# A change to a kernel

A Trainium2 kernel in Tile. Each change is traced through the code before it is run; then its result is given, and at the end why.

## The inputs

From the reference program:

~~~python
kernel_name = 'mk_conv_seq_d4_conv_nchw512_2cd87b'
~~~

The reference program's inputs, by name, type and shape:

~~~text
x: float32 [4, 512, 32, 32]
L0_conv_Wp: float32 [1536, 512]
L0_conv_bp: float32 [1536]
L0_conv_Wo: float32 [512, 512]
L0_conv_bo: float32 [512]
L1_conv_wq: float32 [64, 512]
L1_conv_bq: float32 [64]
L1_conv_wk: float32 [64, 512]
L1_conv_bk: float32 [64]
L1_conv_wv: float32 [512, 512]
L1_conv_bv: float32 [512]
L1_conv_gamma: float32 [1]
L2_conv_norm_w: float32 [512]
L2_conv_w_qkv: float32 [1536, 512]
L2_conv_b_qkv: float32 [1536]
L2_conv_w_proj: float32 [512, 512]
L2_conv_b_proj: float32 [512]
L3_conv_norm_w: float32 [512]
L3_conv_norm_b: float32 [512]
L3_conv_qkv_w: float32 [1536, 512]
L3_conv_qkv_b: float32 [1536]
L3_conv_proj_w: float32 [512, 512]
L3_conv_proj_b: float32 [512]
~~~

## The kernel

This version passes the check below.

~~~python
from contextlib import ExitStack
import numpy as np
import concourse.bacc as bacc
import concourse.bass as bass
import concourse.tile as tile
from concourse import mybir
from concourse._compat import with_exitstack
from concourse.bass_utils import run_bass_kernel_spmd
from concourse.masks import make_identity
F32 = mybir.dt.float32
AF = mybir.ActivationFunctionType
ALU = mybir.AluOpType
AX = mybir.AxisListType
P = 128
B = 4
C = 512
S = 1024
NC = C // P
NT = S // P
TB = 512
NTB = S // TB
QT = TB // P
M = 64
GROUP = 16
COLS = [
    ("bqkv0", 12),
    ("bo0", 4),
    ("nw2", 4),
    ("bqkv2", 12),
    ("bo2", 4),
    ("nw3", 4),
    ("nb3", 4),
    ("bqkv3", 12),
    ("bo3", 4),
]
COL = {}
for _name, _n in COLS:
    COL[_name] = sum(n for _, n in COLS[: len(COL)])
NCOLS = sum(n for _, n in COLS)
@with_exitstack
def conv_seq(ctx: ExitStack, tc: tile.TileContext, d: dict, out: bass.AP):
    nc = tc.nc
    const = ctx.enter_context(tc.tile_pool(name="const", bufs=1))
    xpool = ctx.enter_context(tc.tile_pool(name="xpool", bufs=1))
    wpool = ctx.enter_context(tc.tile_pool(name="wpool", bufs=1))
    work = ctx.enter_context(tc.tile_pool(name="work", bufs=1))
    small = ctx.enter_context(tc.tile_pool(name="small", bufs=4))
    PSUM = bass.MemoryType.PSUM
    ps_acc = ctx.enter_context(tc.tile_pool(name="ps_acc", bufs=2, space=PSUM))
    ps_sc = ctx.enter_context(tc.tile_pool(name="ps_sc", bufs=2, space=PSUM))
    ps_tr = ctx.enter_context(tc.tile_pool(name="ps_tr", bufs=2, space=PSUM))
    def acc_tile():
        return ps_acc.tile([P, TB], F32, tag="acc", name="acc")
    def load_wqkv(src, split=False):
        t = wpool.tile([P, NC, 3 * C], F32, tag="wqkv", name="wqkv")
        v = src.rearrange("(c p) o -> p c o", p=P)
        if split:
            return t, v
        nc.sync.dma_start(t, v)
        return t
    def load_wo(src):
        t = wpool.tile([P, NC, C], F32, tag="wo", name="wo")
        nc.sync.dma_start(t, src.rearrange("(c p) o -> p c o", p=P))
        return t
    xs = [xpool.tile([P, NC, S], F32, tag=f"x{b}", name=f"x{b}") for b in range(B)]
    xin = d["x"].rearrange("b (c p) s -> b p c s", p=P)
    xout = out.rearrange("b (c p) s -> b p c s", p=P)
    cols = const.tile([P, NCOLS], F32, name="cols")
    nc.sync.dma_start(cols, d["cols"])
    wqkv, wview = load_wqkv(d["wqkv0"], split=True)
    for c in range(NC):
        nc.sync.dma_start(xs[0][:, c, :], xin[0, :, c, :])
        nc.sync.dma_start(wqkv[:, c, :], wview[:, c, :])
    wo = load_wo(d["wo0"])
    for b in range(1, B):
        nc.sync.dma_start(xs[b], xin[b])
    wqk1 = work.tile([P, NC, 2 * M], F32, tag="xn", bufs=2, name="wqk1")
    nc.sync.dma_start(wqk1, d["wqk1"].rearrange("(c p) o -> p c o", p=P))
    wv1 = work.tile([P, NC, C], F32, tag="xn", bufs=2, name="wv1")
    nc.sync.dma_start(wv1, d["wv1"].rearrange("(c p) o -> p c o", p=P))
    bq1 = const.tile([M, 1], F32, name="bq1")
    nc.sync.dma_start(bq1, d["bq1"])
    bk1 = const.tile([P, M], F32, name="bk1")
    nc.sync.dma_start(bk1, d["bk1"].partition_broadcast(P))
    gamma = const.tile([P, 1], F32, name="gamma")
    nc.sync.dma_start(gamma, d["gamma"].partition_broadcast(P))
    ident = const.tile([P, P], F32, name="ident")
    make_identity(nc, ident)
    ones = const.tile([P, P], F32, name="ones")
    nc.vector.memset(ones, 1.0)
    eps = const.tile([P, 1], F32, name="eps")
    nc.vector.memset(eps, 1e-5)
    gmat = const.tile([P, P // GROUP, GROUP], F32, name="gmat")
    nc.vector.memset(gmat, 1.0 / GROUP)
    nc.gpsimd.affine_select(
        out=gmat, in_=gmat, pattern=[[-GROUP, P // GROUP], [0, GROUP]],
        compare_op=ALU.is_ge, fill=0.0, base=0, channel_multiplier=1,
    )
    nc.gpsimd.affine_select(
        out=gmat, in_=gmat, pattern=[[GROUP, P // GROUP], [0, GROUP]],
        compare_op=ALU.is_ge, fill=0.0, base=GROUP - 1, channel_multiplier=-1,
    )
    def col(name, c, p0=0, p1=P):
        return cols[p0:p1, COL[name] + c : COL[name] + c + 1]
    def project_qkv(wqkv, bias, scale, src):
        q = work.tile([P, NC, S], F32, tag="q", name="q")
        k = work.tile([P, NC, S], F32, tag="k", name="k")
        v = work.tile([P, NT, C], F32, tag="v", name="v")
        for tb in range(NTB):
            xb = src(tb)
            for o in range(2 * NC):
                ps = acc_tile()
                for c in range(NC):
                    nc.tensor.matmul(
                        ps, lhsT=wqkv[:, c, bass.ts(o, P)], rhs=xb[:, c, :],
                        start=(c == 0), stop=(c == NC - 1),
                    )
                if o < NC:
                    nc.vector.tensor_scalar(
                        q[:, o, bass.ts(tb, TB)], ps, col(bias, o), scale, ALU.add, ALU.mult
                    )
                else:
                    nc.scalar.activation(
                        k[:, o - NC, bass.ts(tb, TB)], ps, AF.Identity, bias=col(bias, o)
                    )
            for t in range(QT):
                ps = acc_tile()
                for c in range(NC):
                    nc.tensor.matmul(
                        ps, lhsT=xb[:, c, bass.ts(t, P)], rhs=wqkv[:, c, 2 * C : 3 * C],
                        start=(c == 0), stop=(c == NC - 1),
                    )
                if t % 2:
                    nc.scalar.copy(v[:, tb * QT + t, :], ps)
                else:
                    nc.vector.tensor_copy(v[:, tb * QT + t, :], ps)
        return q, k, v
    def attention(b, q, k, v, heads, bias, wo, bo, hooks, last):
        hd = C // heads
        nk = max(1, hd // P)
        x = xs[b]
        items = [(qb, h, t) for qb in range(NTB) for h in range(heads) for t in range(QT)]
        probs, pts, ots = {}, {}, {}
        def head_rows(h):
            if hd >= P:
                return [h * nk + i for i in range(nk)], 0, P
            per = P // hd
            return [h // per], (h % per) * hd, (h % per + 1) * hd
        def scores(i):
            qb, h, t = items[i]
            chunks, p0, p1 = head_rows(h)
            ps = ps_sc.tile([P, S], F32, tag="sc", name="sc")
            for half in range(NTB):
                for n, c in enumerate(chunks):
                    nc.tensor.matmul(
                        ps[:, bass.ts(half, TB)],
                        lhsT=q[p0:p1, c, bass.ts(qb * QT + t, P)],
                        rhs=k[p0:p1, c, bass.ts(half, TB)],
                        start=(n == 0), stop=(n == len(chunks) - 1),
                    )
            nmax = small.tile([P, 1], F32, tag="nmax", name="nmax")
            nc.vector.tensor_reduce(nmax, ps, AX.X, ALU.max, negate=True)
            pr = work.tile([P, S], F32, tag="pr", bufs=2, name="pr")
            rs = small.tile([P, 1], F32, tag="rs", name="rs")
            nc.scalar.activation(pr, ps, AF.Exp, bias=nmax, accum_out=rs)
            ri = small.tile([P, 1], F32, tag="ri", name="ri")
            nc.vector.reciprocal(ri, rs)
            nc.vector.tensor_scalar(pr, pr, ri, None, ALU.mult)
            probs[i] = pr
        def transposes(i):
            qb, h, t = items[i]
            if t == 0:
                pts[qb, h] = [
                    work.tile([P, NT // 2, TB], F32, tag="pt", bufs=3, name="pt") for _ in range(2)
                ]
            pr = probs.pop(i)
            for half in range(2):
                ps = ps_tr.tile([P, NT // 2, P], F32, tag="tr", name="tr")
                for j in range(NT // 2):
                    nc.tensor.transpose(ps[:, j, :], pr[:, bass.ts(half * (NT // 2) + j, P)], ident)
                dst = pts[qb, h][half][:, :, bass.ts(t, P)]
                if half:
                    nc.scalar.copy(dst, ps)
                else:
                    nc.vector.tensor_copy(dst, ps)
        def values(qb, h):
            pt = pts.pop((qb, h))
            if h == 0:
                ots[qb] = work.tile([P, NC, TB], F32, tag="ot", name="ot")
            chunks, p0, p1 = head_rows(h)
            for c in chunks:
                ps = acc_tile()
                for j in range(NT):
                    nc.tensor.matmul(
                        ps[p0:p1, :],
                        lhsT=v[:, j, c * P + p0 : c * P + p1],
                        rhs=pt[j // (NT // 2)][:, j % (NT // 2), :],
                        start=(j == 0), stop=(j == NT - 1),
                    )
                nc.scalar.activation(
                    ots[qb][p0:p1, c, :], ps[p0:p1, :], AF.Identity,
                    bias=col(bias, 2 * NC + c, p0, p1),
                )
        def project_out(qb):
            ot = ots.pop(qb)
            for o in range(NC):
                ps = acc_tile()
                for c in range(NC):
                    nc.tensor.matmul(
                        ps, lhsT=wo[:, c, bass.ts(o, P)], rhs=ot[:, c, :],
                        start=(c == 0), stop=(c == NC - 1),
                    )
                xv = x[:, o, bass.ts(qb, TB)]
                nc.vector.scalar_tensor_tensor(xv, ps, col(bo, o), xv, ALU.add, ALU.add)
                if last:
                    nc.sync.dma_start(xout[b, :, o, bass.ts(qb, TB)], xv)
        n, due = len(items), {}
        i = 0
        while i < n + 2 or due:
            if i < n:
                scores(i)
            if 0 <= i - 2 < n:
                transposes(i - 2)
                qb, h, t = items[i - 2]
                if t == QT - 1:
                    due.setdefault(i + 1, []).append((values, (qb, h)))
                    if h == heads - 1:
                        due.setdefault(i + 2, []).append((project_out, (qb,)))
            for f, args in due.pop(i, []):
                f(*args)
            if i in hooks:
                hooks[i]()
            i += 1
    def attention_layer(wqkv, wo, bias, bo, heads, norm=None, after_qkv=None, last=False):
        scale = float(C // heads) ** -0.5
        steps = NTB * heads * QT
        ready = {}
        def normed(b, tb):
            ready[b, tb] = norm(b, tb)
        if norm is not None:
            for tb in range(NTB):
                normed(0, tb)
        for b in range(B):
            if norm is None:
                src = lambda tb: xs[b][:, :, bass.ts(tb, TB)]
            else:
                src = lambda tb: ready.pop((b, tb))
            q, k, v = project_qkv(wqkv, bias, scale, src)
            hooks = {}
            if norm is not None and b + 1 < B:
                for tb in range(NTB):
                    hooks[steps // 2 + tb * steps // 4] = lambda tb=tb: normed(b + 1, tb)
            if b == B - 1 and after_qkv is not None:
                after_qkv()
            attention(b, q, k, v, heads, bias, wo, bo, hooks, last)
    attention_layer(wqkv, wo, "bqkv0", "bo0", heads=8)
    wqkv = load_wqkv(d["wqkv2"])
    wo = load_wo(d["wo2"])
    bv1 = work.tile([P, C], F32, tag="pr", bufs=2, name="bv1")
    nc.sync.dma_start(bv1, d["bv1"].partition_broadcast(P))
    def softplus(z, e, u, l):
        nc.vector.scalar_tensor_tensor(e, z, -1.0, z, ALU.mult, ALU.min)
        nc.scalar.activation(e, e, AF.Exp)
        nc.vector.tensor_scalar(u, e, 1.0, None, ALU.add)
        nc.scalar.activation(l, u, AF.Ln)
        nc.vector.scalar_tensor_tensor(u, u, 1.0, e, ALU.subtract, ALU.subtract)
        nc.vector.tensor_tensor(l, l, u, ALU.subtract)
        nc.vector.scalar_tensor_tensor(z, z, 0.0, l, ALU.max, ALU.add)
    def linear_attention(b):
        x = xs[b]
        qbuf = work.tile([P, NC, S], F32, tag="q", name="qbuf")
        qf = qbuf[:M, 0, :]
        for tb in range(NTB):
            ps = acc_tile()
            for c in range(NC):
                nc.tensor.matmul(
                    ps[:M, :], lhsT=wqk1[:, c, 0:M], rhs=x[:, c, bass.ts(tb, TB)],
                    start=(c == 0), stop=(c == NC - 1),
                )
            nc.scalar.activation(qf[:, bass.ts(tb, TB)], ps[:M, :], AF.Identity, bias=bq1)
        softplus(qf, qbuf[:M, 1, :], qbuf[:M, 2, :], qbuf[:M, 3, :])
        kbuf = work.tile([P, 4, NT, M], F32, tag="k", name="kbuf")
        kf = kbuf[:, 0]
        ps = acc_tile()
        for t in range(NT):
            for c in range(NC):
                nc.tensor.matmul(
                    ps[:, bass.ts(t, M)], lhsT=x[:, c, bass.ts(t, P)], rhs=wqk1[:, c, M : 2 * M],
                    start=(c == 0), stop=(c == NC - 1),
                )
        for t in range(NT):
            nc.vector.tensor_tensor(kf[:, t, :], ps[:, bass.ts(t, M)], bk1, ALU.add)
        softplus(kf, kbuf[:, 1], kbuf[:, 2], kbuf[:, 3])
        v = work.tile([P, NT, C], F32, tag="v", name="v1")
        for t in range(NT):
            ps = acc_tile()
            for c in range(NC):
                nc.tensor.matmul(
                    ps, lhsT=x[:, c, bass.ts(t, P)], rhs=wv1[:, c, :],
                    start=(c == 0), stop=(c == NC - 1),
                )
            nc.vector.tensor_tensor(v[:, t, :], ps, bv1, ALU.add)
        gate = small.tile([P, NC], F32, tag="gate", name="gate")
        gsum = small.tile([P, NC], F32, tag="gsum", name="gsum")
        nc.vector.tensor_reduce(gate, x, AX.X, ALU.max)
        nc.vector.tensor_reduce(gsum, x, AX.X, ALU.add)
        nc.vector.scalar_tensor_tensor(gate, gsum, 1.0 / S, gate, ALU.mult, ALU.add)
        nc.vector.tensor_scalar(gate, gate, gamma, None, ALU.mult)
        kv = work.tile([M, C], F32, tag="pt", bufs=3, name="kv")
        ps = acc_tile()
        for t in range(NT):
            nc.tensor.matmul(
                ps[:M, :], lhsT=kf[:, t, :], rhs=v[:, t, :], start=(t == 0), stop=(t == NT - 1)
            )
        nc.scalar.copy(kv, ps[:M, :])
        ksum = small.tile([M, M], F32, tag="ksum", bufs=2, name="ksum")
        ps = acc_tile()
        for t in range(NT):
            nc.tensor.matmul(
                ps[:M, :M], lhsT=kf[:, t, :], rhs=ones[:, :M], start=(t == 0), stop=(t == NT - 1)
            )
        nc.vector.tensor_scalar(ksum, ps[:M, :M], 1e-6, None, ALU.add)
        for tb in range(NTB):
            qv = qf[:, bass.ts(tb, TB)]
            ps = acc_tile()
            nc.tensor.matmul(ps[:M, :], lhsT=ksum, rhs=qv, start=True, stop=True)
            rd = work.tile([M, TB], F32, tag="pt", bufs=3, name="rd")
            nc.vector.reciprocal(rd, ps[:M, :])
            nc.vector.tensor_tensor(qv, qv, rd, ALU.mult)
            for o in range(NC):
                ps = acc_tile()
                nc.tensor.matmul(ps, lhsT=kv[:, bass.ts(o, P)], rhs=qv, start=True, stop=True)
                xv = x[:, o, bass.ts(tb, TB)]
                nc.vector.scalar_tensor_tensor(
                    xv, ps, gate[:, o : o + 1], xv, ALU.mult, ALU.add
                )
    for b in range(B):
        linear_attention(b)
    def layer_norm(b, tb):
        x = xs[b][:, :, bass.ts(tb, TB)]
        xn = work.tile([P, NC, TB], F32, tag="xn", bufs=2, name="ln")
        mean = acc_tile()
        for c in range(NC):
            nc.tensor.matmul(mean, lhsT=ones, rhs=x[:, c, :], start=(c == 0), stop=(c == NC - 1))
        for c in range(NC):
            nc.vector.scalar_tensor_tensor(
                xn[:, c, :], mean, -1.0 / C, x[:, c, :], ALU.mult, ALU.add
            )
        var = acc_tile()
        for c in range(NC):
            sq = work.tile([P, TB], F32, tag="sq", bufs=2, name="sq")
            nc.scalar.activation(sq, xn[:, c, :], AF.Square)
            nc.tensor.matmul(var, lhsT=ones, rhs=sq, start=(c == 0), stop=(c == NC - 1))
        rstd = work.tile([P, TB], F32, tag="sq", bufs=2, name="rstd")
        nc.scalar.activation(rstd, var, AF.Sqrt, bias=eps, scale=1.0 / C)
        nc.vector.reciprocal(rstd, rstd)
        for c in range(NC):
            nc.vector.scalar_tensor_tensor(
                xn[:, c, :], xn[:, c, :], col("nw2", c), rstd, ALU.mult, ALU.mult
            )
        return xn
    wqkv3 = []
    attention_layer(
        wqkv, wo, "bqkv2", "bo2", heads=1, norm=layer_norm,
        after_qkv=lambda: wqkv3.append(load_wqkv(d["wqkv3"])),
    )
    affine = {}
    def group_norm(b, tb):
        x = xs[b]
        if tb == 0:
            stats = small.tile([P, NC, NTB, nc.vector.BN_STATS_DIM], F32, tag="st", bufs=1, name="st")
            mv = small.tile([P, NC, 2], F32, tag="mv", bufs=1, name="mv")
            for c in range(NC):
                for t in range(NTB):
                    nc.vector.bn_stats(stats[:, c, t, :], x[:, c, bass.ts(t, TB)])
                nc.vector.bn_aggr(mv[:, c, :], stats[:, c, :, :].rearrange("p t s -> p (t s)"))
            g = gmat.rearrange("p a b -> p (a b)")
            ps = acc_tile()
            nc.tensor.matmul(
                ps[:, : 2 * NC], lhsT=g, rhs=mv.rearrange("p c s -> p (c s)"), start=True, stop=True
            )
            gs = small.tile([P, NC, 2], F32, tag="gs", bufs=1, name="gs")
            nc.vector.tensor_copy(gs.rearrange("p c s -> p (c s)"), ps[:, : 2 * NC])
            gm, gv = gs[:, :, 0], gs[:, :, 1]
            dm = small.tile([P, NC], F32, tag="dm", bufs=1, name="dm")
            nc.vector.tensor_tensor(dm, mv[:, :, 0], gm, ALU.subtract)
            nc.vector.tensor_tensor(dm, dm, dm, ALU.mult)
            ps = acc_tile()
            nc.tensor.matmul(ps[:, :NC], lhsT=g, rhs=dm, start=True, stop=True)
            a = small.tile([P, NC], F32, tag="ga", bufs=2, name="ga")
            sh = small.tile([P, NC], F32, tag="gb", bufs=2, name="gb")
            nc.vector.tensor_tensor(a, ps[:, :NC], gv, ALU.add)
            nc.scalar.activation(a, a, AF.Sqrt, bias=eps)
            nc.vector.reciprocal(a, a)
            nc.vector.tensor_tensor(a, a, cols[:, COL["nw3"] : COL["nw3"] + NC], ALU.mult)
            nc.vector.tensor_tensor(sh, gm, a, ALU.mult)
            nc.vector.tensor_tensor(sh, cols[:, COL["nb3"] : COL["nb3"] + NC], sh, ALU.subtract)
            affine[b] = a, sh
        a, sh = affine[b]
        xn = work.tile([P, NC, TB], F32, tag="xn", bufs=2, name="gn")
        for c in range(NC):
            nc.vector.tensor_scalar(
                xn[:, c, :], x[:, c, bass.ts(tb, TB)], a[:, c : c + 1], sh[:, c : c + 1],
                ALU.mult, ALU.add,
            )
        return xn
    wo = load_wo(d["wo3"])
    attention_layer(wqkv3[0], wo, "bqkv3", "bo3", heads=4, norm=group_norm, last=True)
def kernel(**inputs):
    f = {n: np.asarray(a) for n, a in inputs.items()}
    t = lambda a: np.ascontiguousarray(a.T)
    by_part = lambda a: a.reshape(8, 3, 64, -1).transpose(1, 0, 2, 3).reshape(1536, -1)
    vectors = [
        by_part(f["L0_conv_bp"]).ravel(),
        f["L0_conv_bo"],
        f["L2_conv_norm_w"],
        f["L2_conv_b_qkv"],
        f["L2_conv_b_proj"],
        f["L3_conv_norm_w"],
        f["L3_conv_norm_b"],
        f["L3_conv_qkv_b"],
        f["L3_conv_proj_b"],
    ]
    arrays = {
        "x": np.ascontiguousarray(f["x"].reshape(B, C, S)),
        "cols": t(np.concatenate(vectors).reshape(NCOLS, P)),
        "wqkv0": t(by_part(f["L0_conv_Wp"])),
        "wo0": t(f["L0_conv_Wo"]),
        "wqk1": t(np.concatenate([f["L1_conv_wq"], f["L1_conv_wk"]])),
        "wv1": t(f["L1_conv_wv"]),
        "bq1": np.ascontiguousarray(f["L1_conv_bq"].reshape(M, 1)),
        "bk1": np.ascontiguousarray(f["L1_conv_bk"]),
        "bv1": np.ascontiguousarray(f["L1_conv_bv"]),
        "gamma": np.ascontiguousarray(f["L1_conv_gamma"]),
        "wqkv2": t(f["L2_conv_w_qkv"]),
        "wo2": t(f["L2_conv_w_proj"]),
        "wqkv3": t(f["L3_conv_qkv_w"]),
        "wo3": t(f["L3_conv_proj_w"]),
    }
    nc = bacc.Bacc("TRN2", target_bir_lowering=False, num_devices=1)
    d = {
        n: nc.dram_tensor(f"in_{n}", a.shape, mybir.dt.from_np(a.dtype), kind="ExternalInput").ap()
        for n, a in arrays.items()
    }
    out = nc.dram_tensor("out_0", (B, C, S), F32, kind="ExternalOutput").ap()
    with tile.TileContext(nc) as tc:
        conv_seq(tc, d, out)
    r = run_bass_kernel_spmd(nc, [{f"in_{n}": a for n, a in arrays.items()}], core_ids=[0])
    return np.asarray(r.results[0]["out_0"]).reshape(B, C, 32, 32)
~~~

## The check

Each version is built for the chip and then run in the instruction-level simulator with its race detector on. The run must end, and the outputs must be finite and agree with the reference within bounds. A version can fail by a data race, a semaphore race, a deadlock, NaN or inf, wrong values, a read of memory that it has not written, or a refusal by the build. The simulator fills memory that was never written with NaN and refuses most reads of bytes that still belong to an earlier tile. Tile gives a tile its slot at its first write; tiles of one tag take their slots in the order in which the code first writes them, while other ready work may be reordered; a deadlock over slots is found when the kernel is built.

## Change 1, to the kernel above

~~~diff
--- before.py
+++ after.py
@@ -22,6 +22,7 @@
 QT = TB // P
 M = 64
 GROUP = 16
+LIMIT = 1e18
 COLS = [
     ("bqkv0", 12),
     ("bo0", 4),
@@ -38,7 +39,7 @@
     COL[_name] = sum(n for _, n in COLS[: len(COL)])
 NCOLS = sum(n for _, n in COLS)
 @with_exitstack
-def conv_seq(ctx: ExitStack, tc: tile.TileContext, d: dict, out: bass.AP):
+def general_path(ctx: ExitStack, tc: tile.TileContext, d: dict, out: bass.AP):
     nc = tc.nc
     const = ctx.enter_context(tc.tile_pool(name="const", bufs=1))
     xpool = ctx.enter_context(tc.tile_pool(name="xpool", bufs=1))
@@ -406,6 +407,416 @@
         return xn
     wo = load_wo(d["wo3"])
     attention_layer(wqkv3[0], wo, "bqkv3", "bo3", heads=4, norm=group_norm, last=True)
+@with_exitstack
+def plain_path(ctx: ExitStack, tc: tile.TileContext, d: dict, out: bass.AP, count):
+    nc = tc.nc
+    const = ctx.enter_context(tc.tile_pool(name="const", bufs=1))
+    xpool = ctx.enter_context(tc.tile_pool(name="xpool", bufs=1))
+    wpool = ctx.enter_context(tc.tile_pool(name="wpool", bufs=1))
+    work = ctx.enter_context(tc.tile_pool(name="work", bufs=1))
+    small = ctx.enter_context(tc.tile_pool(name="small", bufs=4))
+    PSUM = bass.MemoryType.PSUM
+    ps_acc = ctx.enter_context(tc.tile_pool(name="ps_acc", bufs=4, space=PSUM))
+    ps_sc = ctx.enter_context(tc.tile_pool(name="ps_sc", bufs=2, space=PSUM))
+    def acc_tile():
+        return ps_acc.tile([P, TB], F32, tag="acc", name="acc")
+    def load_wqkv(src, split=False):
+        t = wpool.tile([P, NC, 3 * C], F32, tag="wqkv", name="wqkv")
+        v = src.rearrange("(c p) o -> p c o", p=P)
+        if split:
+            return t, v
+        nc.sync.dma_start(t, v)
+        return t
+    def load_wo(src):
+        t = wpool.tile([P, NC, C], F32, tag="wo", name="wo")
+        nc.sync.dma_start(t, src.rearrange("(c p) o -> p c o", p=P))
+        return t
+    def load_bv(src):
+        t = wpool.tile([P, C], F32, tag="bv", name="bv")
+        nc.sync.dma_start(t, src.partition_broadcast(P))
+        return t
+    xs = [xpool.tile([P, NC, S], F32, tag=f"x{b}", name=f"x{b}") for b in range(B)]
+    xin = d["x"].rearrange("b (c p) s -> b p c s", p=P)
+    xout = out.rearrange("b (c p) s -> b p c s", p=P)
+    cols = const.tile([P, NCOLS], F32, name="cols")
+    nc.sync.dma_start(cols, d["cols"])
+    wqkv, wview = load_wqkv(d["wqkv0"], split=True)
+    for c in range(NC):
+        nc.sync.dma_start(xs[0][:, c, :], xin[0, :, c, :])
+        nc.sync.dma_start(wqkv[:, c, :], wview[:, c, :])
+    bv = load_bv(d["bv0"])
+    wo = load_wo(d["wo0"])
+    for b in range(1, B):
+        nc.sync.dma_start(xs[b], xin[b])
+    wqk1 = work.tile([P, NC, 2 * M], F32, tag="xn", bufs=2, name="wqk1")
+    nc.sync.dma_start(wqk1, d["wqk1"].rearrange("(c p) o -> p c o", p=P))
+    wv1 = work.tile([P, NC, C], F32, tag="xn", bufs=2, name="wv1")
+    nc.sync.dma_start(wv1, d["wv1"].rearrange("(c p) o -> p c o", p=P))
+    bq1 = const.tile([M, 1], F32, name="bq1")
+    nc.sync.dma_start(bq1, d["bq1"])
+    bk1 = const.tile([P, M], F32, name="bk1")
+    nc.sync.dma_start(bk1, d["bk1"].partition_broadcast(P))
+    gamma = const.tile([P, 1], F32, name="gamma")
+    nc.sync.dma_start(gamma, d["gamma"].partition_broadcast(P))
+    ones = const.tile([P, P], F32, name="ones")
+    nc.vector.memset(ones, 1.0)
+    eps = const.tile([P, 1], F32, name="eps")
+    nc.vector.memset(eps, 1e-5)
+    top = const.tile([P, TB], F32, name="top")
+    nc.vector.memset(top, 0.0)
+    gmat = const.tile([P, P // GROUP, GROUP], F32, name="gmat")
+    nc.vector.memset(gmat, 1.0 / GROUP)
+    nc.gpsimd.affine_select(
+        out=gmat, in_=gmat, pattern=[[-GROUP, P // GROUP], [0, GROUP]],
+        compare_op=ALU.is_ge, fill=0.0, base=0, channel_multiplier=1,
+    )
+    nc.gpsimd.affine_select(
+        out=gmat, in_=gmat, pattern=[[GROUP, P // GROUP], [0, GROUP]],
+        compare_op=ALU.is_ge, fill=0.0, base=GROUP - 1, channel_multiplier=-1,
+    )
+    def col(name, c, p0=0, p1=P):
+        return cols[p0:p1, COL[name] + c : COL[name] + c + 1]
+    later = []
+    def tick():
+        for item in later:
+            item[0] -= 1
+        while later and later[0][0] <= 0:
+            later.pop(0)[1]()
+    def project_qkv(wqkv, bv, bias, scale, src):
+        q = work.tile([P, NC, S], F32, tag="q", name="q")
+        k = work.tile([P, NC, S], F32, tag="k", name="k")
+        v = work.tile([P, NT, C], F32, tag="v", name="v")
+        for tb in range(NTB):
+            xb = src(tb)
+            for o in range(2 * NC):
+                ps = acc_tile()
+                for c in range(NC):
+                    nc.tensor.matmul(
+                        ps, lhsT=wqkv[:, c, bass.ts(o, P)], rhs=xb[:, c, :],
+                        start=(c == 0), stop=(c == NC - 1),
+                    )
+                if o < NC:
+                    nc.vector.tensor_scalar(
+                        q[:, o, bass.ts(tb, TB)], ps, col(bias, o), scale, ALU.add, ALU.mult
+                    )
+                else:
+                    nc.scalar.activation(
+                        k[:, o - NC, bass.ts(tb, TB)], ps, AF.Identity, bias=col(bias, o)
+                    )
+                tick()
+            for t in range(QT):
+                ps = acc_tile()
+                for c in range(NC):
+                    nc.tensor.matmul(
+                        ps, lhsT=xb[:, c, bass.ts(t, P)], rhs=wqkv[:, c, 2 * C : 3 * C],
+                        start=(c == 0), stop=(c == NC - 1),
+                    )
+                nc.vector.tensor_tensor(v[:, tb * QT + t, :], ps, bv, ALU.add)
+                tick()
+        return q, k, v
+    def attention(b, q, k, v, heads, wo, bo, hooks, last):
+        hd = C // heads
+        nk = max(1, hd // P)
+        pair = hd < P
+        x = xs[b]
+        groups = NC // nk
+        nsteps = NT if pair else NT // 2
+        steps = [
+            (qb, g, i) for qb in range(NTB) for g in range(groups) for i in range(nsteps)
+        ]
+        pts, accs, outs, ots = {}, {}, {}, {}
+        def scores(n):
+            qb, g, i = steps[n]
+            ps = ps_sc.tile([P, 2, TB], F32, tag="sc", name="sc")
+            for s in range(2):
+                p0, p1 = (s * hd, (s + 1) * hd) if pair else (0, P)
+                j = i if pair else 2 * i + s
+                for m in range(nk):
+                    c = g * nk + m
+                    nc.tensor.matmul(
+                        ps[:, s, :], lhsT=k[p0:p1, c, bass.ts(j, P)],
+                        rhs=q[p0:p1, c, bass.ts(qb, TB)], start=(m == 0), stop=(m == nk - 1),
+                    )
+            pt = work.tile([P, 2, TB], F32, tag="pt", bufs=4, name="pt")
+            nc.scalar.activation(pt, ps, AF.Exp)
+            pts[n] = pt
+            if i == 1:
+                accs[qb, g] = acc = work.tile([P, 2, TB], F32, tag="sum", bufs=2, name="sum")
+                nc.vector.tensor_tensor(acc, pts[n - 1], pt, ALU.add)
+            elif i > 1:
+                acc = accs[qb, g]
+                nc.vector.tensor_tensor(acc, acc, pt, ALU.add)
+            if i == nsteps - 1 and not pair:
+                nc.vector.tensor_tensor(acc[:, 0, :], acc[:, 0, :], acc[:, 1, :], ALU.add)
+        def values(n):
+            qb, g, i = steps[n]
+            pt = pts.pop(n)
+            if i == 0:
+                outs[qb, g] = [acc_tile() for _ in range(nk)]
+            for s in range(2):
+                j = i if pair else 2 * i + s
+                first, final = j == 0, j == NT - 1
+                for m, ps in enumerate(outs[qb, g]):
+                    c0 = (g * nk + m) * P
+                    if pair:
+                        ps = ps[s * hd : (s + 1) * hd, :]
+                        lhsT = v[:, j, c0 + s * hd : c0 + (s + 1) * hd]
+                    else:
+                        lhsT = v[:, j, c0 : c0 + P]
+                    nc.tensor.matmul(ps, lhsT=lhsT, rhs=pt[:, s, :], start=first, stop=final)
+        def normalise(qb, g):
+            acc = accs.pop((qb, g))
+            ps = ps_sc.tile([P, 2, TB], F32, tag="sc", name="rowsum")[:, 0, :]
+            if pair:
+                for s in range(2):
+                    nc.tensor.matmul(
+                        ps[s * hd : (s + 1) * hd, :], lhsT=ones[:, :hd], rhs=acc[:, s, :],
+                        start=True, stop=True,
+                    )
+            else:
+                nc.tensor.matmul(ps, lhsT=ones, rhs=acc[:, 0, :], start=True, stop=True)
+            rd = work.tile([P, TB], F32, tag="sq", bufs=3, name="rd")
+            nc.vector.reciprocal(rd, ps)
+            nc.vector.tensor_tensor(top, top, ps, ALU.max)
+            if g == 0:
+                ots[qb] = work.tile([P, NC, TB], F32, tag="ot", name="ot")
+            for m, o in enumerate(outs.pop((qb, g))):
+                nc.vector.tensor_tensor(ots[qb][:, g * nk + m, :], o, rd, ALU.mult)
+            nc.vector.tensor_tensor(top, top, rd, ALU.max)
+        def project_out(qb):
+            ot = ots.pop(qb)
+            for o in range(NC):
+                if groups > 1:
+                    ps = acc_tile()
+                else:
+                    if o % 2 == 0:
+                        two = ps_sc.tile([P, 2, TB], F32, tag="sc", name="proj")
+                    ps = two[:, o % 2, :]
+                for c in range(NC):
+                    nc.tensor.matmul(
+                        ps, lhsT=wo[:, c, bass.ts(o, P)], rhs=ot[:, c, :],
+                        start=(c == 0), stop=(c == NC - 1),
+                    )
+                xv = x[:, o, bass.ts(qb, TB)]
+                nc.vector.scalar_tensor_tensor(xv, ps, col(bo, o), xv, ALU.add, ALU.add)
+                if last:
+                    nc.sync.dma_start(xout[b, :, o, bass.ts(qb, TB)], xv)
+        parts = []
+        for n in range(len(steps) + 2):
+            if n < len(steps):
+                scores(n)
+            if n >= 2:
+                values(n - 2)
+                qb, g, i = steps[n - 2]
+                tick()
+                if i == nsteps - 1:
+                    later.append([1, lambda qb=qb, g=g: normalise(qb, g)])
+                    if g == groups - 1:
+                        later.append([3, lambda qb=qb: project_out(qb)])
+            while parts:
+                parts.pop()()
+            if n in hooks and (rest := hooks[n]()):
+                parts.append(rest)
+    def flush():
+        while later:
+            later.pop(0)[1]()
+    def attention_layer(wqkv, wo, bv, bias, bo, heads, norm=None, after_qkv=None, last=False):
+        scale = float(C // heads) ** -0.5
+        nsteps = NTB * min(heads, NC) * (NT if heads > NC else NT // 2)
+        ready = {}
+        def normed(b, tb):
+            ready[b, tb], rest = norm(b, tb)
+            return rest
+        if norm is not None:
+            for rest in [normed(0, tb) for tb in range(NTB)]:
+                if rest:
+                    rest()
+        for b in range(B):
+            if norm is None:
+                src = lambda tb: xs[b][:, :, bass.ts(tb, TB)]
+            else:
+                src = lambda tb: ready.pop((b, tb))
+            q, k, v = project_qkv(wqkv, bv, bias, scale, src)
+            flush()
+            hooks = {}
+            if norm is not None and b + 1 < B:
+                for tb in range(NTB):
+                    hooks[nsteps // 2 + tb * nsteps // 4] = lambda tb=tb: normed(b + 1, tb)
+            if b == B - 1 and after_qkv is not None:
+                after_qkv()
+            attention(b, q, k, v, heads, wo, bo, hooks, last)
+        flush()
+    attention_layer(wqkv, wo, bv, "bqkv0", "bo0", heads=8)
+    wqkv = load_wqkv(d["wqkv2"])
+    wo = load_wo(d["wo2"])
+    bv1 = load_bv(d["bv1"])
+    def softplus(z, e, u, l):
+        nc.vector.scalar_tensor_tensor(e, z, -1.0, z, ALU.mult, ALU.min)
+        nc.scalar.activation(e, e, AF.Exp)
+        nc.vector.tensor_scalar(u, e, 1.0, None, ALU.add)
+        nc.scalar.activation(l, u, AF.Ln)
+        nc.vector.scalar_tensor_tensor(u, u, 1.0, e, ALU.subtract, ALU.subtract)
+        nc.vector.tensor_tensor(l, l, u, ALU.subtract)
+        nc.vector.scalar_tensor_tensor(z, z, 0.0, l, ALU.max, ALU.add)
+    def linear_attention(b):
+        x = xs[b]
+        qbuf = work.tile([P, NC, S], F32, tag="q", name="qbuf")
+        qf = qbuf[:M, 0, :]
+        for tb in range(NTB):
+            ps = acc_tile()
+            for c in range(NC):
+                nc.tensor.matmul(
+                    ps[:M, :], lhsT=wqk1[:, c, 0:M], rhs=x[:, c, bass.ts(tb, TB)],
+                    start=(c == 0), stop=(c == NC - 1),
+                )
+            nc.scalar.activation(qf[:, bass.ts(tb, TB)], ps[:M, :], AF.Identity, bias=bq1)
+        softplus(qf, qbuf[:M, 1, :], qbuf[:M, 2, :], qbuf[:M, 3, :])
+        kbuf = work.tile([P, 4, NT, M], F32, tag="k", name="kbuf")
+        kf = kbuf[:, 0]
+        ps = acc_tile()
+        for t in range(NT):
+            for c in range(NC):
+                nc.tensor.matmul(
+                    ps[:, bass.ts(t, M)], lhsT=x[:, c, bass.ts(t, P)], rhs=wqk1[:, c, M : 2 * M],
+                    start=(c == 0), stop=(c == NC - 1),
+                )
+        for t in range(NT):
+            nc.vector.tensor_tensor(kf[:, t, :], ps[:, bass.ts(t, M)], bk1, ALU.add)
+        softplus(kf, kbuf[:, 1], kbuf[:, 2], kbuf[:, 3])
+        v = work.tile([P, NT, C], F32, tag="v", name="v1")
+        for t in range(NT):
+            ps = acc_tile()
+            for c in range(NC):
+                nc.tensor.matmul(
+                    ps, lhsT=x[:, c, bass.ts(t, P)], rhs=wv1[:, c, :],
+                    start=(c == 0), stop=(c == NC - 1),
+                )
+            nc.vector.tensor_tensor(v[:, t, :], ps, bv1, ALU.add)
+        gate = small.tile([P, NC], F32, tag="gate", name="gate")
+        gsum = small.tile([P, NC], F32, tag="gsum", name="gsum")
+        nc.vector.tensor_reduce(gate, x, AX.X, ALU.max)
+        nc.vector.tensor_reduce(gsum, x, AX.X, ALU.add)
+        nc.vector.scalar_tensor_tensor(gate, gsum, 1.0 / S, gate, ALU.mult, ALU.add)
+        nc.vector.tensor_scalar(gate, gate, gamma, None, ALU.mult)
+        kv = work.tile([M, C], F32, tag="ot", name="kv")
+        ps = acc_tile()
+        for t in range(NT):
+            nc.tensor.matmul(
+                ps[:M, :], lhsT=kf[:, t, :], rhs=v[:, t, :], start=(t == 0), stop=(t == NT - 1)
+            )
+        nc.scalar.copy(kv, ps[:M, :])
+        ksum = small.tile([M, M], F32, tag="ksum", bufs=2, name="ksum")
+        ps = acc_tile()
+        for t in range(NT):
+            nc.tensor.matmul(
+                ps[:M, :M], lhsT=kf[:, t, :], rhs=ones[:, :M], start=(t == 0), stop=(t == NT - 1)
+            )
+        nc.vector.tensor_scalar(ksum, ps[:M, :M], 1e-6, None, ALU.add)
+        for tb in range(NTB):
+            qv = qf[:, bass.ts(tb, TB)]
+            ps = acc_tile()
+            nc.tensor.matmul(ps[:M, :], lhsT=ksum, rhs=qv, start=True, stop=True)
+            rd = work.tile([M, TB], F32, tag="sq", bufs=3, name="rd")
+            nc.vector.reciprocal(rd, ps[:M, :])
+            nc.vector.tensor_tensor(qv, qv, rd, ALU.mult)
+            for o in range(NC):
+                ps = acc_tile()
+                nc.tensor.matmul(ps, lhsT=kv[:, bass.ts(o, P)], rhs=qv, start=True, stop=True)
+                xv = x[:, o, bass.ts(tb, TB)]
+                nc.vector.scalar_tensor_tensor(
+                    xv, ps, gate[:, o : o + 1], xv, ALU.mult, ALU.add
+                )
+    for b in range(B):
+        linear_attention(b)
+    def layer_norm(b, tb):
+        x = xs[b][:, :, bass.ts(tb, TB)]
+        xn = work.tile([P, NC, TB], F32, tag="xn", bufs=2, name="ln")
+        ps = ps_sc.tile([P, 2, TB], F32, tag="sc", name="lnsums")
+        mean, var = ps[:, 0, :], ps[:, 1, :]
+        for c in range(NC):
+            nc.tensor.matmul(mean, lhsT=ones, rhs=x[:, c, :], start=(c == 0), stop=(c == NC - 1))
+        for c in range(NC):
+            nc.vector.scalar_tensor_tensor(
+                xn[:, c, :], mean, -1.0 / C, x[:, c, :], ALU.mult, ALU.add
+            )
+        def rest():
+            for c in range(NC):
+                sq = work.tile([P, TB], F32, tag="sq", bufs=3, name="sq")
+                nc.scalar.activation(sq, xn[:, c, :], AF.Square)
+                nc.tensor.matmul(var, lhsT=ones, rhs=sq, start=(c == 0), stop=(c == NC - 1))
+            rstd = work.tile([P, TB], F32, tag="sq", bufs=3, name="rstd")
+            nc.scalar.activation(rstd, var, AF.Sqrt, bias=eps, scale=1.0 / C)
+            nc.vector.reciprocal(rstd, rstd)
+            for c in range(NC):
+                nc.vector.scalar_tensor_tensor(
+                    xn[:, c, :], xn[:, c, :], col("nw2", c), rstd, ALU.mult, ALU.mult
+                )
+        return xn, rest
+    bv = load_bv(d["bv2"])
+    wqkv3 = []
+    attention_layer(
+        wqkv, wo, bv, "bqkv2", "bo2", heads=1, norm=layer_norm,
+        after_qkv=lambda: wqkv3.append(load_wqkv(d["wqkv3"])),
+    )
+    affine = {}
+    def group_norm(b, tb):
+        x = xs[b]
+        if tb == 0:
+            stats = small.tile([P, NC, NTB, nc.vector.BN_STATS_DIM], F32, tag="st", bufs=1, name="st")
+            mv = small.tile([P, NC, 2], F32, tag="mv", bufs=1, name="mv")
+            for c in range(NC):
+                for t in range(NTB):
+                    nc.vector.bn_stats(stats[:, c, t, :], x[:, c, bass.ts(t, TB)])
+                nc.vector.bn_aggr(mv[:, c, :], stats[:, c, :, :].rearrange("p t s -> p (t s)"))
+            g = gmat.rearrange("p a b -> p (a b)")
+            ps = acc_tile()
+            nc.tensor.matmul(
+                ps[:, : 2 * NC], lhsT=g, rhs=mv.rearrange("p c s -> p (c s)"), start=True, stop=True
+            )
+            gs = small.tile([P, NC, 2], F32, tag="gs", bufs=1, name="gs")
+            nc.vector.tensor_copy(gs.rearrange("p c s -> p (c s)"), ps[:, : 2 * NC])
+            gm, gv = gs[:, :, 0], gs[:, :, 1]
+            dm = small.tile([P, NC], F32, tag="dm", bufs=1, name="dm")
+            nc.vector.tensor_tensor(dm, mv[:, :, 0], gm, ALU.subtract)
+            nc.vector.tensor_tensor(dm, dm, dm, ALU.mult)
+            ps = acc_tile()
+            nc.tensor.matmul(ps[:, :NC], lhsT=g, rhs=dm, start=True, stop=True)
+            a = small.tile([P, NC], F32, tag="ga", bufs=2, name="ga")
+            sh = small.tile([P, NC], F32, tag="gb", bufs=2, name="gb")
+            nc.vector.tensor_tensor(a, ps[:, :NC], gv, ALU.add)
+            nc.scalar.activation(a, a, AF.Sqrt, bias=eps)
+            nc.vector.reciprocal(a, a)
+            nc.vector.tensor_tensor(a, a, cols[:, COL["nw3"] : COL["nw3"] + NC], ALU.mult)
+            nc.vector.tensor_tensor(sh, gm, a, ALU.mult)
+            nc.vector.tensor_tensor(sh, cols[:, COL["nb3"] : COL["nb3"] + NC], sh, ALU.subtract)
+            affine[b] = a, sh
+        a, sh = affine[b]
+        xn = work.tile([P, NC, TB], F32, tag="xn", bufs=2, name="gn")
+        for c in range(NC):
+            nc.vector.tensor_scalar(
+                xn[:, c, :], x[:, c, bass.ts(tb, TB)], a[:, c : c + 1], sh[:, c : c + 1],
+                ALU.mult, ALU.add,
+            )
+        return xn, None
+    wo = load_wo(d["wo3"])
+    bv = load_bv(d["bv3"])
+    attention_layer(wqkv3[0], wo, bv, "bqkv3", "bo3", heads=4, norm=group_norm, last=True)
+    ok = const.tile([P, TB], F32, name="ok")
+    nc.vector.tensor_scalar(ok, top, LIMIT, None, ALU.is_le)
+    row = const.tile([P, 1], F32, name="row")
+    nc.vector.tensor_reduce(row, ok, AX.X, ALU.min)
+    ps = acc_tile()
+    nc.tensor.matmul(ps[:1, :1], lhsT=row, rhs=ones[:, :1], start=True, stop=True)
+    nc.vector.tensor_copy(count, ps[:1, :1])
+@with_exitstack
+def conv_seq(ctx: ExitStack, tc: tile.TileContext, d: dict, out: bass.AP):
+    nc = tc.nc
+    flag = ctx.enter_context(tc.tile_pool(name="flag", bufs=1))
+    count = flag.tile([1, 1], mybir.dt.int32, name="count")
+    plain_path(tc, d, out, count)
+    good = nc.values_load(count, min_val=0, max_val=P)
+    with tc.If(good < P):
+        general_path(tc, d, out)
 def kernel(**inputs):
     f = {n: np.asarray(a) for n, a in inputs.items()}
     t = lambda a: np.ascontiguousarray(a.T)
@@ -436,6 +847,9 @@
         "wo2": t(f["L2_conv_w_proj"]),
         "wqkv3": t(f["L3_conv_qkv_w"]),
         "wo3": t(f["L3_conv_proj_w"]),
+        "bv0": np.ascontiguousarray(by_part(f["L0_conv_bp"]).ravel()[2 * C :]),
+        "bv2": np.ascontiguousarray(f["L2_conv_b_qkv"][2 * C :]),
+        "bv3": np.ascontiguousarray(f["L3_conv_qkv_b"][2 * C :]),
     }
     nc = bacc.Bacc("TRN2", target_bir_lowering=False, num_devices=1)
     d = {
~~~

### Trace

1. Hunks, in order.
   - `LIMIT = 1e18` is added, and the old body is renamed `general_path`.
   - `plain_path` is new. PSUM: tag `acc` has 4 slots of one bank, tag `sc` has 2 slots of two banks. SBUF: new tags `bv` and `sum` (2); `sq` (3), `pt` (4) of 4 KiB, and consts `top`, `ok`, `row`.
   - Scores are computed transposed (keys on partitions), exp has no max subtraction, row sums come from a ones matmul, and work is deferred through `later`, `tick` and `parts`.
   - A new `conv_seq` holds `count`, calls `plain_path`, and runs `general_path` under `tc.If(good < P)`.
   - The host adds `bv0`, `bv2`, `bv3`.

2. Does SBUF hold it? Tiles are rounded up to 32 bytes per partition here.
   - Plain: x 65536; wqkv 24576, wo 8192, bv 2048; work is xn 16384, q, k, v 49152, pt 16384, sum 8192, sq 6144, ot 8192. That makes 204800. Consts are 256+32+256+32+512+32+2048+512+2048+32 = 5760. Small is about 1184, flag 32. The total is 211776.
   - General: 65536+32768+110592 = 208896, consts 2144, small about 1568, flag 32, total 212640.
   - The Trainium skill gives about 208 KiB usable, 212992 bytes. Each path's pools belong to its own exit stack, so the two do not add. Both fit, the second narrowly.

3. PSUM: plain uses 4 + 2·2 = 8 banks; general uses 2 + 4 + 2 = 8 after plain has closed its pools. Exactly full each time.

4. Is the transposed attention the same mathematics? `lhsT=k[...ts(j, P)]`, `rhs=q[...ts(qb, TB)]` gives [128 keys, 512 queries]. `values` contracts keys against `v[:, j, ...]`, giving [channels, queries]. `lhsT=ones` sums `acc` over partitions and broadcasts the sum to each output row. The v bias is now added to v, and normalised weights sum to 1, so the result equals the old bias after the product. `bv0` takes `[2 * C :]` of the by-part order, which is the v third, as `col(bias, 2 * NC + c)` was. Equivalent.

5. Trips of `acc` for heads=4 (nsteps 4): i=0 writes nothing. At i=1, `acc` = pts[n-1] + pt, and pts[n-1] is still present because `values(n-2)` pops one older. At i=2 and 3 it adds; at i=3 the two halves are folded into `acc[:, 0, :]`. For heads=8, i runs 0..7, with the two halves being two heads and no fold. Every key chunk 0..7 is counted once.

6. Do row tiles share a bank in the pair case? s=0 uses rows 0–63 into bank 0 of `ps`, s=1 rows 64–127 into bank 1, so different row tiles never write one bank here. In `values`, the two heads open groups in one bank on partitions 0–63 and 64–127. Does one head's `start=first` erase the other's bits? The Trainium skill's PSUM page makes the zero region bank × written 32-partition quadrants, and says groups in different quadrants are independent. The outputs are quadrants 0–1 and 2–3, so neither clears the other.

7. Slots of `acc`, heads=1 (nk=4, 8 steps). `outs[0,0]` takes all four at n=2. Its last values run at n=5, which appends normalise with 1. At n=6 the order is `scores(6)`, `values(4)` (i=0 of qb 1, four new `acc` tiles), and only then `tick()`, which issues `normalise(0,0)`. The new tiles wait for tiles whose last readers come later in the code. Is that a cycle?
   - `normalise` first writes `sc` (rowsum), `sq` and `ot`, no `acc` tile, so tag order on `acc` does not stand in its way.
   - The rowsum comes after `scores(6)` in `sc`; at most that needs exps of 5 and 6, into pt5 and pt6, with pt4 held, three of four slots.
   - `acc` sums were completed by n=3; `ot` of the previous image was drained by its `project_out`.
   - Ready work may be ordered past the blocked matmul, so rowsum, reciprocal and the four multiplies can run, which frees all four slots.

8. The same at an image boundary: `normalise(1,0)` is appended at n=9 and issued by the first tick of the next `project_qkv`, after o=0 has asked for `acc`. Again normalise needs only `sc`, `sq`, `ot`. `project_out` with groups == 1 takes `sc` too, via `two`, so it does not queue behind an `acc` tile. In the last image `flush()` issues both.

9. `sc` holders for heads=1: hooks at n=4 and n=6 open `lnsums`, closed by `parts` at n=5 and n=7. At n=5, `scores(5)` takes the other slot once exp 4 is done. At n=6 the rowsum comes after the first `lnsums` closed and before the second opens. At the layer's start both `lnsums` tiles fill the two slots and both rests then finish with no new `sc` tile between. No stall remains.

10. heads=8 and 4: at most two `outs` tiles are live while `project_out` or `group_norm` cycles the free ones; slots come from a free pool, so a held tile does not block its successors. `sum`: group g is read by normalise at n0+3, group g+2 asks at n0+6 or later; two suffice. `ot`: `project_out` is issued at n0+5, the next block's first normalise at n0+7 or later for heads=4, and n0+11 for heads=8.

11. `bv` has one slot: bv0 is finished at the layer 0 flush, bv1 is loaded before `linear_attention`, bv2 after its code, bv3 after layer 2. Each load follows its predecessor's readers. `kv` in `ot` is [64, 512] fp32, 2 KiB inside 8 KiB.

12. Operands: each new Vector instruction has at most one PSUM input (`top` with `ps`, `o` with `rd`, `ps` with `bv`). In `plain_path` GpSimd touches only `gmat`. `top` is set by memset before its first max. Rowsum reads only the bank half it wrote.

13. The flag: `ok` is 1 where `top` ≤ 1e18, `row` is the minimum, and the ones matmul gives 128 when all pass. `count` is copied as int32 128, so `good < P` is false and the second path is skipped. If it were taken, it would reload x and rewrite `out`. The definition of `values_load` is not printed.

14. Does exp overflow without the max? fp32 needs a score above about 88. Layers 2 and 3 use normalised inputs and all `attention_layer` calls scale by hd^-0.5. Input magnitudes are not printed, so no overflow follows from the shown lines.

15. Weighing: no certain fault appears. The riskiest access is the four new `acc` tiles of step 7, ahead of the normalise that frees the old four; it is closed by `ps = ps_sc.tile([P, 2, TB], F32, tag="sc", name="rowsum")[:, 0, :]`, which keeps normalise off that tag. Remaining doubt lies in that reordering, the score range and the If. The forecast is a pass.

Verdict before the run: it passes the check (chance of passing: 80 in 100).

### Result

The version passed the check. It also gave the right result on a Trainium2 chip.

## Why change 1 passed

A near version deadlocked:

~~~text
DeadlockException: Deadlock detected!
Tile wqkv_5514 (needed by I-5515, InstDMACopy from kernel.py::428) is waiting for a slot of tag 'wqkv' (without tag= or offset=, a tile's tag is its name) of pool 'wpool' (bufs=1); all of that tag's slots are held by wqkv_3246.
Tile wo_5756 (needed by I-5757, InstDMACopy from kernel.py::432) is waiting for a slot of tag 'wo' (without tag= or offset=, a tile's tag is its name) of pool 'wpool' (bufs=1); all of that tag's slots are held by wo_3248.
[cut]
~~~

From that version to this one:

~~~diff
--- before.py
+++ after.py
@@ -587,5 +587,10 @@
             ot = ots.pop(qb)
             for o in range(NC):
-                ps = acc_tile()
+                if groups > 1:
+                    ps = acc_tile()
+                else:
+                    if o % 2 == 0:
+                        two = ps_sc.tile([P, 2, TB], F32, tag="sc", name="proj")
+                    ps = two[:, o % 2, :]
                 for c in range(NC):
                     nc.tensor.matmul(
~~~

The place most likely to break is layer 2, with `heads=1`. There `nk` is 4, so `outs[qb, g] = [acc_tile() for _ in range(nk)]` takes all four `acc` slots.

Block 0's `project_out` is queued with 3 at n=5 and issued at n=8. By then `values(4)`, at n=6, has given the `acc` slots to block 1. Block 1 frees them only in its normalise multiplies, which write `ots[1]`. Tag `ot` has one slot, held by `ots[0]` until `project_out(0)` has read it.

In the near version `project_out` always calls `acc_tile()`. It therefore waits for block 1's accumulators, which wait for `ot`, which waits for `project_out`. In this version `two = ps_sc.tile([P, 2, TB], F32, tag="sc", name="proj")` moves the projection off `acc` when `groups` is 1, and that breaks the cycle.

The printed message shows only `wqkv` and `wo` loads waiting on `wqkv_3246` and `wo_3248`. These are likely downstream: the layer-2 weights keep unissued readers. The `acc` and `ot` waits are likely among the cut lines. The rule comes from the code and the message: a one-slot tag passes on only after its holder's last reader.

The trace in hindsight. The forecast was right. Step 8 decided it: "`project_out` with groups == 1 takes `sc` too, via `two`, so it does not queue behind an `acc` tile". That is exactly the line in which the near version differs. The step looked at the image boundary; the sharper place, n=8 within one image, and the part played by the single `ot` slot were not traced, since step 10 gives `ot` only for the other head counts.

The byte sums 211776 and 212640 recount.

The result settles the reordering in step 7. It does not settle how large the sums get: sums past `LIMIT` would make `good < P` true, and `general_path` would then rewrite `out`. Step 13 rested on the unprinted `values_load`; the pass shows that it builds and runs, but nothing printed shows which way the If went.

To carry over. When accumulators fill every slot of a PSUM tag and the next block starts before the previous block's deferred projection, check that the projection takes its tile from another tag, particularly if its input sits in a one-slot tag that the next block must write before freeing its accumulators.
